# A change to a kernel

A Trainium2 kernel in raw Bass. Each change is traced through the code before it is run; then its result is given, and at the end why.

## The inputs

From the reference program:

~~~python
kernel_name = 'mk_flamingo_gated_d1_seqx_r2_c97a7b'
~~~

The reference program's inputs, by name, type and shape:

~~~text
x: float32 [8, 224, 512]
ctx_1024: float32 [8, 750, 512]
mask_Bx1xSxS2_ik0: int32 [8, 1, 224, 750]
g_xattn: float32 [1]
g_ffn: float32 [1]
L0_xattn_W_q: float32 [512, 512]
L0_xattn_W_k: float32 [512, 512]
L0_xattn_W_v: float32 [512, 512]
L0_xattn_W_o: float32 [512, 512]
L0_ffn_gate_w: float32 [8, 512]
L0_ffn_w_gate: float32 [8, 2048, 512]
L0_ffn_w_up: float32 [8, 2048, 512]
L0_ffn_w_down: float32 [8, 512, 2048]
~~~

## The kernel

This version passes the check below. Parts that the changes do not touch are left out, as marked.

~~~python
from contextlib import ExitStack
from dataclasses import dataclass
import concourse.bass as bass
from concourse import mybir
F32 = mybir.dt.float32
F32R = mybir.dt.float32r
BF16 = mybir.dt.bfloat16
I32 = mybir.dt.int32
U32 = mybir.dt.uint32
ALU = mybir.AluOpType
ACT = mybir.ActivationFunctionType
AX_X = mybir.AxisListType.X
ds = bass.ds
B, S, D = 8, 224, 512
S2 = 750
H, DK = 16, 32
E, I = 8, 2048
TOPK = S // E * 2
P = 128
DC = D // P
QP, QC = 112, S // 112
KP, KC = 125, S2 // 125
KN = 376
SK = 2 * KN
HG, NG = 4, H // 4
VH = 8
VT = KC // 2
PAIR = 2 * S
# ... lines 29 to 31 left out
SLOTS = B * TOPK
RP, RG = 2 * TOPK, B // 2
IC = I // P
UNIT = 2 * DC * P
GU, DU = IC, IC // 2
# ... lines 37 to 42 stand in the diff
E_OVER = HG + 1
FREE_TILES = 2 * HG - E_OVER
C_ID = 0
C_COS = C_ID + P
C_SIN = C_COS + S
C_SEL = C_SIN + S
C_EVEN = C_SEL + RG * E
C_ODD = C_EVEN + 1
C_BASE = C_ODD + 1
C_END = C_BASE + 1
BE = B * E
ROTATE = [(d + DK // 2) % DK for d in range(DK)]
def after(eng, sem, value):
# ... lines 56 to 61 stand in the diff
    v_out: object
    k_split: list
    e_t: list
    c_raw: list
    ks: object
    q_hi: object
    q_lo: object
    x_t: object
    xn: object
    xT: object
    q_rot: object
    q_cos: object
    qs: object
    mq: object
    stats: object
    mv: object
    var: object
    rstd: object
    minus_half: object
    wq: object
    wq_in: object
    x_in: object
    mq_done: object
    ahead_step: object
    mv_done: list
    var_done: object
    rstd_done: list
    xn_done: object
    ahead_made: object
    ahead_free: object
    qrot_done: object
    qsin_done: object
    qsum_done: object
    qhi_done: object
    qlo_done: object
# ... lines 97 to 100 left out
def program(nc, ctxT, x, maskq, wk, wv, wq, wo, gatew, gx, gf, wstream, consts, rotations, out):
    kd = nc.dram_tensor("k_split", (B, NG, 2, P, SK), F32, kind="Internal").ap()
    vd = nc.dram_tensor("v_rows", (B, 2, KP, KC * VH * DK), F32, kind="Internal").ap()
    xn_rows = nc.dram_tensor("xn_rows", (B * S, D), F32, kind="Internal").ap()
    out_rows = out.rearrange("b s d -> (b s) d")
    with ExitStack() as top:
        def sem(name):
            return top.enter_context(nc.semaphore(name))
        def sb(stack, name, shape, dt=F32):
            return stack.enter_context(nc.sbuf_tensor(name, shape, dt))
        def ps(stack, name, shape, dt=F32):
            return stack.enter_context(nc.psum_tensor(name, shape, dt))
        cst = sb(top, "cst", [P, C_END])
        ident = cst[:, C_ID:C_ID + P]
        cos, sin = cst[:, C_COS:C_COS + S], cst[:, C_SIN:C_SIN + S]
# ... lines 116 to 122 stand in the diff
            with ExitStack() as early:
                v_out = sb(early, "v_out", [KP, 2, KC, VH * DK])
                k_split = [sb(early, f"k_split{j}", [P, 2, SK], F32R) for j in range(2)]
            e_t = [sb(mid, f"e_t{j}", [KP, KC // 2, PAIR]) for j in range(E_OVER)]
# ... lines 127 to 141 stand in the diff
                ahead_step=sem("ahead_step"), mv_done=[sem(f"mv_done{j}") for j in range(2)], var_done=sem("var_done"),
                rstd_done=[sem(f"rstd_done{j}") for j in range(2)], xn_done=sem("xn_done"), ahead_made=sem("ahead_made"),
                ahead_free=sem("ahead_free"), qrot_done=sem("qrot_done"), qsin_done=sem("qsin_done"), qsum_done=sem("qsum_done"),
                qhi_done=sem("qhi_done"), qlo_done=sem("qlo_done"), qs_in=[sem(f"qs_in{j}") for j in range(NG)],
                ks_in=[sem(f"ks_in{j}") for j in range(KSLOTS // 2)], k_stored=[sem(f"k_stored{j}") for j in range(2)],
# ... lines 147 to 154 stand in the diff
        w_hi = sb(st, "w_hi", [P, 2, DC, D], F32R)
        w_lo = sb(st, "w_lo", [P, 2, DC, D], F32R)
        graw = sb(st, "graw", [P, 2])
        rot = sb(st, "rot", [P, 2, SK])
        cos, sin = rot[:, 0], rot[:, 1]
        c_hi = [sb(st, f"c_hi{j}", [P, DC, SK], F32R) for j in range(2)]
        c_lo = [sb(st, f"c_lo{j}", [P, DC, SK], F32R) for j in range(2)]
        k_cos = [sb(st, f"k_cos{j}", [P, SK]) for j in range(2)]
        k_rot = [sb(st, f"k_rot{j}", [P, SK]) for j in range(2)]
        x_t, xn, xT, q_rot, q_cos, q_hi, q_lo, qs, mq = (both.x_t, both.xn, both.xT, both.q_rot, both.q_cos, both.q_hi, both.q_lo,
                                                         both.qs, both.mq)
        stats, mv, var, rstd, minus_half, wq_sb = both.stats, both.mv, both.var, both.rstd, both.minus_half, both.wq
        ident, q_cosines, q_sines = cst[:, C_ID:C_ID + P], cst[:, C_COS:C_COS + S], cst[:, C_SIN:C_SIN + S]
        k_ps = [ps(st, f"k_ps{j}", [P, 2, 512]) for j in range(2)]
        v_ps = [ps(st, f"v_ps{j}", [P, 512]) for j in range(VBANKS)]
        q_ps = ps(st, "q_ps", [P, 512])
# ... lines 171 to 192 left out
        with nc.Block() as block:
            @block.sync
            def _(sp):
                def hold(s_, v_):
                    if not (isinstance(v_, int) and v_ <= 0):
                        sp.wait_ge(s_, v_)
                        sp.nop(nofuse=True)
                def load_ctx(i, j):
                    if not (isinstance(i, int) and i == 0):
                        hold(ctx_lo[j], DC * i)
                    sp.dma_start(c_raw[j][:], ctxT[ds(2 * i + j, 1)].rearrange("o p c n -> p (o c) n")).then_inc(ctx_in[j], 16)
                def store_k(i, j, g):
                    hold(klo_done[g % 2], turn(i, j, g) + 1)
                    sp.dma_start(kd[ds(2 * i + j, 1), g].rearrange("o h p n -> p (o h) n"), k_split[g % 2][:].bitcast(F32)).then_inc(k_stored[g % 2], 16)
# ... lines 207 to 223 left out
                def load_x(b):
                    hold(xn_done, QC * b)
                    sp.dma_start(x_t[:], x[b:b + 1].rearrange("o p c n -> p (o c) n")).then_inc(x_in, 16)
# ... lines 227 to 232 left out
                for c in range(DC):
                    sp.dma_start(wraw[:, 0, c], wk[:, c]).then_inc(wk_in[c], 16)
                    sp.dma_start(c_raw[0][:, c], ctxT[0, :, c]).then_inc(ctx0_in[c], 16)
                sp.dma_start(wraw[:, 1], wv).then_inc(wv_in, 16)
                load_ctx(0, 1)
                sp.dma_start(graw[:, 0:1], gx).then_inc(gains_in, 16)
                sp.dma_start(graw[:, 1:2], gf).then_inc(gains_in, 16)
                load_x(0)
                sp.dma_start(mq[:, :, 0:S2].bitcast(I32), maskq[0:1].rearrange("o p c n -> p (o c) n")).then_inc(mq0_in, 16)
                pair(0, False)
                sp.dma_start(wq_sb[:], wq).then_inc(wq_in, 16)
# ... lines 244 to 251 left out
            def _(pool):
                pool.dma_start(rot[:], rotations).then_inc(consts_in, 16)
                pool.dma_start(cst[:], consts).then_inc(consts_in, 16)
                for j in range(2):
                    nc.gpsimd.memset(c_hi[j][:, :, S2:SK].bitcast(F32), 0.0)
                    nc.gpsimd.memset(c_lo[j][:, :, S2:SK].bitcast(F32), 0.0).then_inc(pads_set, 1)
                nc.gpsimd.memset(minus_half[:], -0.5).then_inc(fill_set, 1)
                nc.gpsimd.memset(mq[:, :, S2:SK], MASKED).then_inc(fill_set, 1)
                def hold(s_, v_):
                    pool.wait_ge(s_, v_)
                    pool.nop(nofuse=True)
# ... lines 263 to 283 left out
            def _(act):
                def high_w(k, c):
# ... lines 286 to 289 left out
                    nc.scalar.activation(w_hi[:, k, c], wraw[:, k, c], ACT.Copy).then_inc(wsplit_hi, 1)
                def high_ctx(i, j, c):
# ... lines 292 to 296 left out
                    nc.scalar.activation(c_hi[j][:, c, 0:S2], c_raw[j][:, c, :], ACT.Copy).then_inc(ctx_hi, 1)
                def high_k(i, j, g):
                    act.wait_ge(ksum_done, group(i, j, g) + 1)
                    after(act, k_stored[g % 2], 16 * turn(i, j, g))
                    nc.scalar.activation(k_split[g % 2][:, 0], k_cos[g % 2][:], ACT.Copy).then_inc(khi_done, 1)
                def copy_v(i, j, c):
                    act.wait_ge(v_made[j], KC * i + c + 1)
                    if c % VT == 0:
                        after(act, v_stored[c // VT], 16 * (2 * i + j))
                    nc.scalar.activation(v_out[:, :, c], v_ps[(KC * j + c) % VBANKS][0:KP, :].rearrange("p (a n) -> p a n", a=2),
                                         ACT.Copy).then_inc(v_copied, 1)
                def x_columns(n):
                    act.wait_ge(ahead_made, F_XT + n + 1)
                    nc.scalar.activation(xT[:, n], q_ps[:, 0:2 * S], ACT.Copy).then_inc(ahead_free, 1)
                def high_q():
                    act.wait_ge(qsum_done, 1)
                    nc.scalar.activation(q_hi[:], q_cos[:], ACT.Copy).then_inc(qhi_done, 1)
# ... lines 314 to 332 left out
                nc.scalar.activation(gains[:], graw[:], ACT.Tanh).then_inc(gains_done, 1)
# ... lines 334 to 338 left out
            def _(dve):
                def low_w(k, c):
                    dve.wait_ge(wsplit_hi, DC * k + c + 1)
                    nc.vector.tensor_tensor(w_lo[:, k, c], wraw[:, k, c], w_hi[:, k, c], ALU.subtract).then_inc(wsplit_lo, 1)
                def low_ctx(i, j, c):
                    dve.wait_ge(ctx_hi, 2 * DC * i + DC * j + c + 1)
                    nc.vector.tensor_tensor(c_lo[j][:, c, 0:S2], c_raw[j][:, c, :], c_hi[j][:, c, 0:S2],
                                            ALU.subtract).then_inc(ctx_lo[j], 1)
                def low_k(i, j, g):
                    s = g % 2
                    dve.wait_ge(khi_done, group(i, j, g) + 1)
                    nc.vector.tensor_tensor(k_split[s][:, 1], k_cos[s][:], k_split[s][:, 0], ALU.subtract).then_inc(klo_done[s], 1)
                def rotate(i, j, g, between):
# ... lines 352 to 359 left out
                    nc.vector.tensor_tensor(halves(k_cos[s][:]), raw, halves(cos), ALU.mult).then_inc(k_free[s], 1)
                    dve.wait_ge(krot_done, n + 1)
                    nc.vector.tensor_tensor(k_rot[s][:], k_rot[s][:], sin, ALU.mult).then_inc(ksin_done, 1)
# ... lines 363 to 378 left out
                def norm(b):
# ... lines 380 to 383 left out
                    for c in range(QC):
                        nc.vector.tensor_scalar(xn[:, c], x_t[:, c], mv[:, 0, c, 0:1], rstd[:, 0, c:c + 1],
                                                ALU.subtract, ALU.mult).then_inc(xn_done, 1)
# ... lines 387 to 397 left out
                def low_q():
                    dve.wait_ge(qhi_done, 1)
                    nc.vector.tensor_tensor(q_lo[:], q_cos[:], q_hi[:], ALU.subtract).then_inc(qlo_done, 1)
                def mask_queries():
                    dve.wait_ge(mq0_in, 16)
                    dve.wait_ge(fill_set, 2)
                    nc.vector.tensor_scalar(mq[:, :, 0:S2], mq[:, :, 0:S2].bitcast(I32), 0, MASKED, ALU.is_equal, ALU.mult).then_inc(mq_done, 1)
# ... lines 405 to 433 left out
            def _(pe):
# ... lines 435 to 459 left out
                def turn_x(n):
# ... lines 461 to 464 left out
                    for c in range(2 * n, 2 * n + 2):
                        for qc in range(QC):
                            a = c % 2 * S + qc * QP
                            mm = nc.tensor.transpose(q_ps[:, a:a + QP], xn[:, qc, c * P:c * P + P], ident[0:QP, 0:QP])
                    mm.then_inc(ahead_made, 1)
                def project_q(n):
# ... lines 471 to 473 left out
                    for g in range(2 * n, 2 * n + 2):
                        for c in range(DC):
                            mm = nc.tensor.matmul(q_ps[:, g % 2 * S:g % 2 * S + S], wq_sb[:, c, g * P:g * P + P],
                                                  xT[:, c // 2, c % 2 * S:c % 2 * S + S], start=(c == 0), stop=(c == DC - 1))
                    mm.then_inc(ahead_made, 1)
                def pair(i, first, last):
                    for j in range(2):
                        for g in range(NG):
                            keys(i, j, g, first and j == 0 and g == 0)
                            if first and j == 0 and g == 0:
# ... lines 484 to 490 left out
                        for k in range(NG, KC):
# ... lines 492 to 496 left out
NS = H * QC
NT = H * KC // 2
SR = 4
MLEAD = 3
VPART = KC // (HG - 1)
XLEAD = 2
DVE_TILES = {0: (0, 1, 2), 1: (1,), 2: (1,), 6: (1, 2), 7: (0, 1), 8: (0,), 10: (2,), 11: (1,), 12: (1,), 13: (0,), 14: (0,), 15: (1,)}
DVE_ALL = sum(len(pcs) for pcs in DVE_TILES.values())
R_Y, R_XNT, R_LOGIT, R_USES = 0, 2, 4, 5
ROUNDS = TOPK // 8
# ... lines 507 to 513 stand in the diff
        ks, qs, mq, x_t, xn, xT = both.ks, both.qs, both.mq, both.x_t, both.xn, both.xT
        q_rot, q_cos, q_hi, q_lo = both.q_rot, both.q_cos, both.q_hi, both.q_lo
        stats, mv, var, rstd, minus_half, wq_sb = both.stats, both.mv, both.var, both.rstd, both.minus_half, both.wq
        vs = [sb(st, f"vs{j}", [KP, KC, VH * DK]) for j in range(2)]
        mq_raw = sb(st, "mq_raw", [QP, QC, S2], I32)
        x_res = sb(st, "x_res", [QP, QC, D])
        sm = sb(st, "sm", [QP, SR, QC, SK])
        least, sums = sb(st, "least", [QP, KSLOTS, QC]), sb(st, "sums", [QP, 2, QC, HG])
        parts, spread = sb(st, "parts", [QP, 2, QC * HG]), sb(st, "spread", [QP, 2, QC, P])
        e_t = [sb(st, f"e_t{j}", [KP, KC // 2, PAIR]) for j in range(E_OVER, 2 * HG)] + both.e_t
        c_r, cx = sb(st, "c_r", [P, S]), sb(st, "cx", [P, NG, S])
        x2 = x_res
        x2o, xn2 = sb(st, "x2o", [QP, QC, D]), sb(st, "xn2", [QP, QC, D])
        flags_sb = sb(st, "flags_sb", [QP, 2, 4, QC])
        lg, ex = sb(st, "lg", [QP, QC, E]), sb(st, "ex", [QP, QC, E])
        aff = sb(st, "aff", [QP, QC, B, E])
        lmax, lsum = sb(st, "lmax", [QP, QC]), sb(st, "lsum", [QP, QC])
        aff8 = [sb(st, f"aff8_{j}", [BE, S]) for j in range(2)]
        top_v, top_i = sb(st, "top_v", [BE, TOPK]), sb(st, "top_i", [BE, TOPK], U32)
        m_ps = [ps(st, f"m_ps{j}", [P, 2, 512]) for j in range(QC)]
        t_ps = [ps(st, f"t_ps{j}", [P, 512]) for j in range(2)]
        o_ps, w_ps = ps(st, "o_ps", [P, 512]), ps(st, "w_ps", [P, 512])
# ... lines 536 to 572 left out
        with nc.Block() as block:
            @block.sync
            def _(sp):
                def hold(s_, v_):
                    if v_ > 0:
                        sp.wait_ge(s_, v_)
                        sp.nop(nofuse=True)
                def load_k(b, h):
                    hold(m_made, NS * b + QC * (h + 2 - KSLOTS))
                    g, k, s = h // HG, h % HG, h % KSLOTS
                    for r, part in ((0, 0), (1, 1), (2, 0)):
                        sp.dma_start(ks[r * WAYS:r * WAYS + WAYS, s:s + 2].bitcast(F32),
                                     kd[ds(b, 1), k:k + 2, part, g * DK:g * DK + DK].rearrange("o g d n -> d (o g) n")).then_inc(ks_in[s // 2], 16)
                def load_v(b, a):
                    hold(pv_done, NG * (b - 1) + VH // HG * (a + 1))
                    sp.dma_start(vs[a][:].rearrange("p c n -> p (c n)"),
                                 vd[ds(b, 1), a].rearrange("o p n -> p (o n)")).then_inc(vs_in[a], 16)
                def load_x(b):
                    hold(xn_done, QC * b)
                    sp.dma_start(x_t[:], x[ds(b, 1)].rearrange("o p c n -> p (o c) n")).then_inc(x_in, 16)
                def load_mq(b):
                    hold(mq_done, b)
                    sp.dma_start(mq_raw[:], maskq[ds(b, 1)].rearrange("o p c n -> p (o c) n")).then_inc(mq_in, 16)
                def load_res(b):
                    hold(rest_free, R_USES * b + 1)
                    hold(x2o_done, QC * b)
                    sp.dma_start(x_res[:], x[ds(b, 1)].rearrange("o p c n -> p (o c) n")).then_inc(xres_in, 16)
                def start():
                    for k in range(KC // VT):
                        hold(v_stored[k], 16)
                    load_v(0, 0)
                def body(b, j, first, last):
                    for t in range(0, H, 2):
                        if t + 6 < H:
                            if not first or t + 6 >= KSLOTS:
                                load_k(b, t + 6)
                        elif not last:
                            load_k(b + 1, t + 6 - H)
                        if t == 0 and not last:
                            load_x(b + 2)
                        if t == 0 and not first:
# ... lines 614 to 618 left out
                        if t == 6 and first:
                            sp.dma_start(wo_sb[:], wo).then_inc(att_in, 16)
                            sp.dma_start(gw_sb[:], gatew).then_inc(att_in, 16)
                        if t == 8 and first:
                            for k in range(KC // VT):
                                hold(v_stored[k], 16 * B)
                            for k in range(2):
                                hold(k_stored[k], 16 * B * NG // 2)
                        if t == 12 and not last:
                            load_v(b + 1, 0)
                def end():
# ... lines 630 to 636 stand in the diff
            def _(pool):
                def hold(s_, v_):
                    if v_ > 0:
                        pool.wait_ge(s_, v_)
                        pool.nop(nofuse=True)
                def stack_q(b, g):
                    hold(qlo_done, b + 1)
                    hold(m_made, NS * (b - 1) + QC * (g * HG + HG))
                    for r, part in ((0, q_hi), (1, q_hi), (2, q_lo)):
                        pool.dma_start(qs[r * WAYS:r * WAYS + WAYS, g * HG:g * HG + HG, :].bitcast(F32),
# ... lines 647 to 653 left out
                def sines(b, n):
                    hold(qrot_done, 2 * b + n + 1)
                    rot = q_rot[:, 2 * n:2 * n + 2]
                    nc.gpsimd.tensor_tensor(rot, rot, sin[:, None, 0:S].broadcast_to((P, 2, S)), ALU.mult).then_inc(qsin_done, 1)
# ... lines 658 to 664 left out
                def spread_parts(b, q):
                    hold(parts_done, NG * b + q + 1)
                    hold(r_made, NG * b + q - 1)
                    nc.gpsimd.tensor_copy(spread[:, q % 2].rearrange("p c (r d) -> p (c r) d", r=HG),
                                          parts[:, q % 2, :, None].broadcast_to((QP, QC * HG, DK))).then_inc(spread_done, 1)
                def store_out(b):
                    hold(x2o_done, QC * b + QC)
                    pool.dma_start(out[ds(b, 1)].rearrange("o (c p) n -> p (o c) n", c=QC), x2o[:]).then_inc(out_stored, 16)
                def store_rows(b):
                    hold(xn2_done, QC * b + QC)
                    pool.dma_start(xn_rows.rearrange("(b c p) n -> b p c n", b=B, c=QC)[ds(b, 1)].rearrange("o p c n -> p (o c) n"),
# ... lines 676 to 712 left out
            def _(act):
                def copy_rows(n, free, sems):
                    for s_, v_ in sems:
                        after(act, s_, v_)
                    nc.scalar.activation(xT[:, n], w_ps[:, 0:2 * S], ACT.Copy).then_inc(free, 1)
# ... lines 718 to 721 left out
                def high_q(b):
# ... lines 723 to 725 left out
                    nc.scalar.activation(q_hi[:], q_cos[:], ACT.Copy).then_inc(qhi_done, 1)
                def exp(b, h, qc):
                    act.wait_ge(masked[qc], H * b + h + 1)
# ... lines 729 to 733 left out
                def empty(b, h, pc):
# ... lines 735 to 737 left out
                    nc.scalar.activation(e_t[h % (2 * HG)][:, pc], t_ps[tile_of(b, h, pc) % 2][0:KP, 0:PAIR], ACT.Copy).then_inc(t_act, 1)
                def copy_parts(b, q):
                    act.wait_ge(r_made, NG * b + q + 1)
                    nc.scalar.activation(c_r[:], o_ps[:, S:PAIR], ACT.Copy).then_inc(r_copied, 1)
# ... lines 742 to 744 left out
                def early_stores():
                    for k in range(KC // VT):
# ... lines 747 to 753 left out
                def body(b, j, first, last):
                    for t in range(H):
                        def next_exp(qc):
                            if t + XLEAD < H:
                                exp(b, t + XLEAD, qc)
                            elif not last:
                                exp(b + 1, t + XLEAD - H, qc)
                        if first and t == FREE_TILES:
                            early_stores()
                        for pc in range(KC // 2):
# ... lines 764 to 767 left out
                        if t % HG == 0:
                            if t >= HG:
                                copy_parts(b, t // HG - 1)
                            elif not first:
# ... lines 772 to 777 left out
                        if not first:
                            if t in (11, 13):
                                x2_columns(b - 1, t // 2 - 5)
                            if t == 15:
# ... lines 782 to 787 stand in the diff
            @block.vector
            def _(dve):
                def hold(s_, v_):
                    if v_ > 0:
                        dve.wait_ge(s_, v_)
                        dve.nop(nofuse=True)
# ... lines 794 to 805 left out
                def norm(b, which, src, dst, s_):
                    dve.wait_ge(rstd_done[which], b + 1)
                    dve.wait_ge(mv_done[which], b + 1)
                    for c in range(QC):
                        nc.vector.tensor_scalar(dst[:, c], src[:, c], mv[:, which, c, 0:1], rstd[:, which, c:c + 1],
                                                ALU.subtract, ALU.mult).then_inc(s_, 1)
                def mask_queries(b):
                    dve.wait_ge(mq_in, 16 * b)
                    for qc in range(QC):
                        after(dve, masked[qc], H * b)
                    nc.vector.tensor_scalar(mq[:, :, 0:S2], mq_raw[:], 0, MASKED, ALU.is_equal, ALU.mult).then_inc(mq_done, 1)
                def mask_scores(b, h, qc):
# ... lines 818 to 820 left out
                    hold(t_made, tile_of(b, h - SR, KC // 2 - 1) + 1)
                    nc.vector.tensor_tensor_reduce(sm[:, h % SR, qc].rearrange("p (a n) -> p a n", a=2), m_ps[qc][0:QP, :, 0:KN],
                                                   mq[:, qc].rearrange("p (a n) -> p a n", a=2), -SCALE, 3e38, ALU.add, ALU.min,
                                                   least[:, h % KSLOTS, qc:qc + 1]).then_inc(masked[qc], 1)
                def empty(b, h, pc):
# ... lines 826 to 828 left out
                    nc.vector.tensor_copy(e_t[h % (2 * HG)][:, pc], t_ps[tile_of(b, h, pc) % 2][0:KP, 0:PAIR]).then_inc(t_dve, 1)
                def invert(b, q):
                    for qc in range(QC):
                        dve.wait_ge(exp_done[qc], H * b + HG * q + HG)
# ... lines 833 to 840 left out
                def turn_q(b, n):
# ... lines 842 to 848 left out
                    nc.vector.tensor_tensor(turned, raw, cos[:, None, 0:S].broadcast_to((P, 2, S)), ALU.mult).then_inc(ahead_free, 1)
# ... lines 850 to 853 left out
                def low_q(b):
                    dve.wait_ge(qhi_done, b + 1)
                    nc.vector.tensor_tensor(q_lo[:], q_cos[:], q_hi[:], ALU.subtract).then_inc(qlo_done, 1)
                def flags(b, j):
                    flag = flags_sb[:, j]
                    after(dve, x2o_done, QC * (b - 1))
                    for qc in range(QC):
                        dve.wait_ge(masked[qc], H * b + KSLOTS + 1)
# ... lines 862 to 866 left out
                def residual(b, c, src):
                    dve.wait_ge(xres_in, 16 * b + 16)
                    dve.wait_ge(rest_made, R_USES * b + R_Y + c + 1)
                    nc.vector.scalar_tensor_tensor(out=x2[:, c], in0=src, scalar=gains[0:QP, 0:1], in1=x_res[:, c],
# ... lines 871 to 874 left out
                def logits(b):
                    dve.wait_ge(rest_made, R_USES * b + R_LOGIT + 1)
                    nc.vector.tensor_copy(lg[:], w_ps[0:QP, 0:QC * E].rearrange("p (c e) -> p c e", c=QC)).then_inc(rest_free, 1)
                    dve.wait_ge(rest_free, R_USES * b + R_LOGIT + 2)
                    done(nc.vector.tensor_reduce(lmax[:], lg[:], AX_X, ALU.max), soft_step, SOFT * b + 1)
                    nc.vector.tensor_tensor(lg[:], lg[:], lmax[:].rearrange("p (c o) -> p c o", o=1).broadcast_to((QP, QC, E)), ALU.subtract).then_inc(lsub_done, 1)
                def affinity(b, j):
# ... lines 882 to 885 left out
                    done(nc.vector.tensor_tensor(ex[:], ex[:], lsum[:].rearrange("p (c o) -> p c o", o=1).broadcast_to((QP, QC, E)), ALU.mult), soft_step, SOFT * b + 4)
                    for c in range(QC):
                        nc.vector.tensor_scalar(aff[:, c, ds(b, 1), :].rearrange("p o e -> p (o e)"), ex[:, c], flag[:, 1, c:c + 1], None,
                                                ALU.add).then_inc(aff_done, 1)
                def rounds():
# ... lines 891 to 896 left out
                        nc.vector.max_index(i8, v8, aff8[r % 2][:])
                        done(nc.vector.match_replace(aff8[(r + 1) % 2][:], v8, aff8[r % 2][:], -8.0), soft_step, SOFT * B + 2 + 2 * r, alone=True)
                    for k, col in enumerate((C_EVEN, C_ODD)):
                        half = cst[0:BE, col:col + 1]
# ... lines 901 to 906 stand in the diff
                        for qc in range(QC):
                            mask_scores(0, h, qc)
                def early_stores():
                    for k in range(KC // VT):
# ... lines 911 to 913 left out
                def next_moments(b):
                    dve.wait_ge(x_in, 16 * (b + 1))
                    dve.wait_ge(xn_done, QC * b)
                    moments(b, 0, x_t)
                def next_norm(b):
                    dve.wait_ge(ahead_made, F_USES * b)
                    norm(b, 0, x_t, xn, xn_done)
                def body(b, j, first, last):
                    for t in range(H):
                        if t % HG == 0:
                            if t >= 2 * HG:
                                normalise(b, t // HG - 2)
                            elif not first:
                                normalise(b - 1, t // HG + 2)
                        if first and t == FREE_TILES:
                            early_stores()
                        for pc in range(KC // 2):
                            if on_dve(t, pc):
                                empty(b, t, pc)
                        if not last and t + MLEAD == H:
                            mask_queries(b + 1)
                        for qc in range(QC):
                            if t + MLEAD < H:
                                mask_scores(b, t + MLEAD, qc)
                            elif not last:
                                mask_scores(b + 1, t + MLEAD - H, qc)
# ... lines 940 to 954 left out
                        if not first:
                            if t in (5, 7):
                                residual(b - 1, t // 2 - 2, w_ps[0:QP, :])
# ... lines 958 to 967 left out
                def end():
                    b = B - 1
                    normalise(b, NG - 2)
                    affinity(b - 1, (b - 1) % 2)
                    normalise(b, NG - 1)
                    for c in range(QC):
                        residual(b, c, m_ps[c][0:QP, 0, :])
# ... lines 975 to 983 stand in the diff
                every_batch(start, body, end)
            @block.tensor
            def _(pe):
                def turn(src, n, s_):
                    for c in range(2 * n, 2 * n + 2):
                        for qc in range(QC):
                            a = c % 2 * S + qc * QP
                            mm = nc.tensor.transpose(w_ps[:, a:a + QP], src[:, qc, c * P:c * P + P], ident[0:QP, 0:QP])
                    mm.then_inc(s_, 1)
                def turn_x(b, n):
# ... lines 994 to 998 left out
                    turn(xn, n, ahead_made)
                def project_q(b, n, k):
# ... lines 1001 to 1003 left out
                    for c in range(DC):
                        mm = nc.tensor.matmul(w_ps[:, k * S:k * S + S], wq_sb[:, c, g * P:g * P + P],
                                              xT[:, c // 2, c % 2 * S:c % 2 * S + S], start=(c == 0), stop=(c == DC - 1))
                    if k == 1:
                        mm.then_inc(ahead_made, 1)
                def project_out(b, qc, k, last):
# ... lines 1010 to 1015 left out
                    for q in range(NG // 2 * k, NG // 2 * k + NG // 2):
                        mm = nc.tensor.matmul(w_ps[0:QP, :], cx[:, q, qc * QP:qc * QP + QP], wo_sb[:, q, :],
# ... lines 1018 to 1020 left out
                def project_last(qc, quads):
                    b = B - 1
                    if quads[0] == 0:
                        pe.wait_ge(masked[qc], H * B)
# ... lines 1025 to 1070 left out
                def turn_rows(b, h, pc):
                    if pc == 0:
                        for qc in range(QC):
                            pe.wait_ge(exp_done[qc], H * b + h + 1)
# ... lines 1075 to 1109 left out
                def body(b, j, first, last):
                    for t in range(H):
# ... lines 1112 to 1143 left out
                        if not first:
# ... lines 1145 to 1153 left out
                        if last and t >= H - QC:
                            project_last(t - (H - QC), (0, 1))
                def end():
# ... lines 1157 to 1160 left out
                    for part in range(HG - 1):
                        values(b, NG - 1, part)
                    for qc in range(QC):
                        project_last(qc, (3,))
                    turn_last()
# ... lines 1166 to 1190 stand in the diff
        gathered, x_turned, xhi_done, xlo_done = sem("gathered"), sem("x_turned"), sem("xhi_done"), sem("xlo_done")
        silu_done, hid_done = sem("silu_done"), [sem(f"hid_done{j}") for j in range(2)]
        hhi_done, hlo_done = sem("hhi_done"), sem("hlo_done")
        cols_act, cols_dve, y_turned = sem("cols_act"), sem("cols_dve"), sem("y_turned")
        y_act, y_dve, scattered = sem("y_act"), sem("y_dve"), sem("scattered")
        def ahead(e, u):
            return (e, u + LEAD) if u + LEAD < NU else (e + 1, u + LEAD - NU)
        def raw_uses(e, u):
            return NU // NRAW * e + u // NRAW
        with nc.Block() as block:
            @block.sync
            def _(sp):
                def hold(s_, v_):
                    sp.wait_ge(s_, v_)
                    sp.nop(nofuse=True)
                def load(e, u):
                    s = u % NRAW
# ... lines 1208 to 1213 stand in the diff
                    for u in range(NU):
                        load(e, u)
            @block.gpsimd
            def _(pool):
                def hold(s_, v_):
                    if not (isinstance(v_, int) and v_ <= 0):
# ... lines 1220 to 1229 stand in the diff
                    hold(scattered, 16 * RG * e)
                    nc.gpsimd.tensor_copy(scatter_i[:], idx_t[:, ds(e, 1), :].rearrange("p o g -> p (o g)")).then_inc(sidx_done, 1)
                    hold(sidx_done, e + 1)
                    hold(y_act, RG // 2 * (e + 1))
                    hold(y_dve, RG // 2 * (e + 1))
# ... lines 1235 to 1241 stand in the diff
                with pool.Fori(1, E - 1) as e:
                    gather(e + 1)
                    scatter(e)
                scatter(E - 1)
                pool.wait_ge(scattered, 16 * RG * E)
            @block.scalar
            def _(act):
                def split_w(e, u):
                    s = u % NRAW
                    act.wait_ge(w_in[s], 16 * (raw_uses(e, u) + 1))
                    after(act, w_used, NU * e + u - NRAW + 1)
                    nc.scalar.activation(w_hi[s][:], w_raw[s][:], ACT.Copy).then_inc(whi_done, 1)
                def split_x(e):
                    act.wait_ge(x_turned, e + 1)
                    for c in range(DC):
                        nc.scalar.activation(xs_hi[:, c], gu_ps[c][:, 0:SLOTS], ACT.Copy).then_inc(xhi_done, 1)
                def scale_rows(e):
                    act.wait_ge(y_turned, e + 1)
                    act.nop(nofuse=True)
                    for g in range(RG // 2):
                        nc.scalar.activation(y_sb[:, g], y_ps[g][0:RP, :], ACT.Copy,
                                             scale=gate_t[:, ds(e, 1), g:g + 1].rearrange("p o g -> p (o g)")).then_inc(y_act, 1)
                def expert(e, first, last):
                    for u in range(NU):
                        if not (last and u + LEAD >= NU):
                            split_w(*ahead(e, u))
                        if u < GU:
                            act.wait_ge(w_used, NU * e + u + 1)
                            nc.scalar.activation(silu[u % 2][:], gu_ps[u % 2 * 2][:, 0:SLOTS], ACT.Silu).then_inc(silu_done, 1)
                            act.wait_ge(hid_done[u % 2], GU // 2 * e + u // 2 + 1)
                            nc.scalar.activation(h_hi[:, u], hid[u % 2][:], ACT.Copy).then_inc(hhi_done, 1)
                        if u == 3 and not first:
                            scale_rows(e - 1)
                        if u == GU + 1 and not last:
                            split_x(e + 1)
                    after(act, y_turned, e)
                    after(act, scattered, 16 * RG * e)
# ... lines 1279 to 1286 stand in the diff
                with act.Fori(1, E - 1) as e:
                    expert(e, False, False)
                expert(E - 1, False, True)
                scale_rows(E - 1)
            @block.vector
            def _(dve):
                def split_w(e, u):
                    s = u % NRAW
                    dve.wait_ge(whi_done, NU * e + u + 1)
                    nc.vector.tensor_tensor(w_lo[s][:], w_raw[s][:], w_hi[s][:], ALU.subtract).then_inc(wlo_done[s], 1)
                def split_x(e):
                    for c in range(DC):
                        dve.wait_ge(xhi_done, DC * e + c + 1)
                        nc.vector.tensor_tensor(xs_lo[:, c], gu_ps[c][:, 0:SLOTS], xs_hi[:, c], ALU.subtract).then_inc(xlo_done, 1)
                def scale_rows(e):
                    dve.wait_ge(y_turned, e + 1)
                    for g in range(RG // 2, RG):
                        nc.vector.tensor_scalar(y_sb[:, g], y_ps[g][0:RP, :], gate_t[:, ds(e, 1), g:g + 1].rearrange("p o g -> p (o g)"),
                                                None, ALU.mult).then_inc(y_dve, 1)
                def expert(e, first, last):
                    for u in range(NU):
                        if not (last and u + LEAD >= NU):
                            split_w(*ahead(e, u))
                        if u < GU:
                            dve.wait_ge(silu_done, GU * e + u + 1)
                            nc.vector.tensor_tensor(hid[u % 2][:], silu[u % 2][:], gu_ps[u % 2 * 2 + 1][:, 0:SLOTS],
                                                    ALU.mult).then_inc(hid_done[u % 2], 1)
                            dve.wait_ge(hhi_done, GU * e + u + 1)
                            nc.vector.tensor_tensor(h_lo[:, u], hid[u % 2][:], h_hi[:, u], ALU.subtract).then_inc(hlo_done, 1)
                        if u == 3 and not first:
                            scale_rows(e - 1)
                        if u == GU + 1 and not last:
                            split_x(e + 1)
                    after(dve, y_turned, e)
                    after(dve, scattered, 16 * RG * e)
                    dve.wait_ge(w_used, NU * (e + 1))
# ... lines 1323 to 1334 stand in the diff
                with dve.Fori(1, E - 1) as e:
                    expert(e, False, False)
                expert(E - 1, False, True)
                scale_rows(E - 1)
            @block.tensor
            def _(pe):
                def turn_rows(e):
                    pe.wait_ge(gathered, 16 * RG * (e + 1))
                    for c in range(DC):
                        for g in range(RG):
                            mm = nc.tensor.transpose(gu_ps[c][:, g * RP:g * RP + RP], xg[:, g, c * P:c * P + P], ident[0:RP, 0:RP])
                    mm.then_inc(x_turned, 1)
                def gate_up(e, u):
                    s = u % NRAW
                    pe.wait_ge(wlo_done[s], raw_uses(e, u) + 1)
# ... lines 1350 to 1352 left out
                    for k in range(2):
                        o = gu_ps[u % 2 * 2 + k][:, 0:SLOTS]
                        for c in range(DC):
                            w = slice((k * DC + c) * P, (k * DC + c + 1) * P)
                            nc.tensor.matmul(o, w_hi[s][:, w], xs_hi[:, c], start=(c == 0), stop=False)
                            nc.tensor.matmul(o, w_hi[s][:, w], xs_lo[:, c], start=False, stop=False)
                            mm = nc.tensor.matmul(o, w_lo[s][:, w], xs_hi[:, c], start=False, stop=(c == DC - 1))
                    mm.then_inc(w_used, 1)
                def down(e, v):
                    s = (GU + v) % NRAW
                    pe.wait_ge(wlo_done[s], raw_uses(e, GU + v) + 1)
                    pe.wait_ge(hlo_done, GU * e + 2 * v + 2)
                    if v == 0:
                        after(pe, y_act, RG // 2 * e)
                        after(pe, y_dve, RG // 2 * e)
                    for k in range(2):
                        i = 2 * v + k
                        for d in range(DC):
                            o, w = y_ps[d][:, 0:SLOTS], slice(k * D + d * P, k * D + d * P + P)
                            nc.tensor.matmul(o, w_hi[s][:, w], h_hi[:, i], start=(i == 0), stop=False)
                            nc.tensor.matmul(o, w_hi[s][:, w], h_lo[:, i], start=False, stop=False)
# ... lines 1374 to 1397 left out
                pe.wait_ge(idx_ready, 1)
# ... lines 1399 to 1404 left out
def kernel(x, ctx_1024, mask_Bx1xSxS2_ik0, g_xattn, g_ffn, L0_xattn_W_q, L0_xattn_W_k, L0_xattn_W_v, L0_xattn_W_o,
# ... lines 1406 to 1434 left out
    wstream = np.empty((E, NU, P, UNIT), f)
# ... lines 1436 to 1452 left out
~~~

## The check

Each version is built for the chip and then run in the instruction-level simulator with its race detector on. The run must end, and the outputs must be finite and agree with the reference within bounds. A version can fail by a data race, a semaphore race, a deadlock, NaN or inf, wrong values, a read of memory that it has not written, or a refusal by the build. The simulator fills memory that was never written with NaN and refuses most reads of bytes that still belong to an earlier tile. The race detector takes semaphore waits and drains, with what follows from them, as order. Queue order serves between TensorE's matmuls and transposes, except in the row-tile case below; on another engine it does not order a compute instruction's write after an earlier compute instruction's read, whatever the distance. It also counts as data races, when nothing orders them, two engines on one PSUM bank and 32-partition quadrant, reads included; two matmuls from different row tiles of one tiling mode into one bank and quadrant; and two Pool instructions in which different Q7 cores both read or both write the same 16 partitions, the cores being counted from each operand's start partition. A wait on an engine's compute instruction covers its earlier compute instructions. Most reads of SBUF or PSUM bytes last written under another tensor's name are refused, padding included.

## Change 1, to the kernel above

~~~diff
--- before.py
+++ after.py
@@ -37,6 +37,7 @@
 NU = GU + DU
 NRAW = 4
 LEAD = 3
+FIRST = 2 * (B // 2) * D + DC * SLOTS + 2 * SLOTS + (2 * E + 2) * (B // 2)
 WAYS = 32
 KSLOTS = 2 * HG
 VBANKS = 3
@@ -56,6 +57,14 @@
     if not (isinstance(value, int) and value <= 0):
         eng.wait_ge(sem, value)
 F_XT, F_Q, F_USES = 0, 2, 4
+@dataclass
+class First:
+    w_raw: object
+    w_hi: object
+    w_lo: object
+    w_in: object
+    whi_done: object
+    wlo_done: object
 @dataclass
 class Both:
     wraw: object
@@ -116,7 +125,6 @@
         gate_all = sb(top, "gate_all", [BE, 2, TOPK])
         row_all = sb(top, "row_all", [BE, 2, TOPK])
         gains = sb(top, "gains", [P, 2])
-        w_in = [sem(f"w_in{j}") for j in range(NRAW)]
         with ExitStack() as mid:
             with ExitStack() as early:
                 wraw = sb(early, "wraw", [P, 2, DC, D])
@@ -127,15 +135,20 @@
             with ExitStack() as early:
                 c_raw = [sb(early, f"c_raw{j}", [P, DC, S2]) for j in range(2)]
             with ExitStack() as late:
-                sb(late, "below", [P, IC * SLOTS - E_OVER * (KC // 2) * PAIR])
-                w_raw = [sb(late, f"w_raw{j}", [P, UNIT]) for j in range(NRAW)]
+                sb(late, "below", [P, FIRST - E_OVER * (KC // 2) * PAIR])
+                first = First(
+                    w_raw=[sb(late, f"w_raw{j}", [P, UNIT]) for j in range(NRAW)],
+                    w_hi=[sb(late, f"ws_hi{j}", [P, UNIT], F32R) for j in range(NRAW)],
+                    w_lo=[sb(late, f"ws_lo{j}", [P, UNIT], F32R) for j in range(NRAW)],
+                    w_in=[sem(f"w_in{j}") for j in range(NRAW)], whi_done=sem("whi_done"),
+                    wlo_done=[sem(f"wlo_done{j}") for j in range(NRAW)])
             ks = sb(mid, "ks", [3 * WAYS, KSLOTS, SK], F32R)
             q_hi, q_lo = sb(mid, "q_hi", [P, NG, S], F32R), sb(mid, "q_lo", [P, NG, S], F32R)
             both = Both(
                 wraw=wraw, v_out=v_out, k_split=k_split, e_t=e_t, c_raw=c_raw, ks=ks, q_hi=q_hi, q_lo=q_lo,
-                x_t=sb(mid, "x_t", [QP, QC, D]), xn=sb(mid, "xn", [QP, QC, D]), xT=sb(mid, "xT", [P, 2, 2 * S]),
+                x_t=sb(mid, "x_t", [QP, QC, D]), xn=sb(mid, "xn", [QP, QC, D]),
                 q_rot=sb(mid, "q_rot", [P, NG, S]), q_cos=sb(mid, "q_cos", [P, NG, S]),
-                qs=sb(mid, "qs", [3 * WAYS, H, S], F32R), mq=sb(mid, "mq", [QP, QC, SK]),
+                qs=sb(mid, "qs", [3 * WAYS, H, S], F32R), xT=sb(mid, "xT", [P, 2, 2 * S]), mq=sb(mid, "mq", [QP, QC, SK]),
                 stats=sb(mid, "stats", [QP, QC, 6]), mv=sb(mid, "mv", [QP, 2, QC, 2]), var=sb(mid, "var", [QP, 2, QC]),
                 rstd=sb(mid, "rstd", [QP, 2, QC]), minus_half=sb(mid, "minus_half", [QP, QC]), wq=sb(mid, "wq_sb", [P, DC, D]),
                 wq_in=sem("wq_in"), x_in=sem("x_in"), mq_done=sem("mq_done"),
@@ -147,8 +160,8 @@
                 v_stored=[sem(f"v_stored{k}") for k in range(KC // VT)])
             project_context(nc, sem, sb, ps, both, ctxT, wk, wv, wq, x, maskq, gx, gf, consts, rotations, kd, vd, cst, gains)
             attend(nc, sem, sb, ps, both, x, maskq, wo, gatew, kd, vd, xn_rows, out, cst, ident,
-                   cos, sin, gains, gate_all, row_all, wstream, w_raw, w_in)
-        experts(nc, sem, sb, ps, w_raw, w_in, wstream, xn_rows, out_rows, cst, ident, gains, gate_all, row_all)
+                   cos, sin, gains, gate_all, row_all, wstream, first)
+        experts(nc, sem, sb, ps, first, wstream, xn_rows, out_rows, cst, ident, gains, gate_all, row_all)
 def project_context(nc, sem, sb, ps, both, ctxT, wk, wv, wq, x, maskq, gx, gf, consts, rotations, kd, vd, cst, gains):
     with ExitStack() as st:
         wraw, c_raw, k_split, v_out = both.wraw, both.c_raw, both.k_split, both.v_out
@@ -507,7 +520,7 @@
 def head_of(turn):
     return HG * (turn % HG) + turn // HG
 def attend(nc, sem, sb, ps, both, x, maskq, wo, gatew, kd, vd, xn_rows, out, cst, ident,
-           cos, sin, gains, gate_all, row_all, wstream, w_raw, w_in):
+           cos, sin, gains, gate_all, row_all, wstream, first):
     with ExitStack() as st:
         wo_sb = sb(st, "wo_sb", [P, DC, D])
         gw_sb = sb(st, "gw_sb", [P, DC, E])
@@ -630,7 +643,7 @@
                     load_res(B - 1)
                     hold(m_made, NS * B)
                     for u in range(NRAW):
-                        sp.dma_start(w_raw[u][:], wstream[u]).then_inc(w_in[u], 16)
+                        sp.dma_start(first.w_raw[u][:], wstream[u]).then_inc(first.w_in[u], 16)
                     sp.wait_ge(x_in, 16 * (B + 1))
                 every_batch(start, body, end)
             @block.gpsimd
@@ -782,6 +795,9 @@
                                 logit_exp(b - 1)
                 def end():
                     copy_parts(B - 1, NG - 1)
+                    for u in range(LEAD):
+                        act.wait_ge(first.w_in[u], 16)
+                        nc.scalar.activation(first.w_hi[u][:], first.w_raw[u][:], ACT.Copy).then_inc(first.whi_done, 1)
                     x2_columns(B - 1, 0)
                     logit_exp(B - 1)
                 every_batch(start, body, end)
@@ -901,6 +917,9 @@
                         nc.vector.tensor_scalar(gate_all[:, k], top_v[:], half, None, ALU.mult)
                         nc.vector.tensor_scalar(row_all[:, k], top_i[:], cst[0:BE, C_BASE:C_BASE + 1], half, ALU.add, ALU.mult)
                 SOFT = 4
+                def low_w(u):
+                    dve.wait_ge(first.whi_done, u + 1)
+                    nc.vector.tensor_tensor(first.w_lo[u][:], first.w_raw[u][:], first.w_hi[u][:], ALU.subtract).then_inc(first.wlo_done[u], 1)
                 def start():
                     nc.vector.memset(flags_sb[:], 0.0).then_inc(rest_free, 1)
                     for h in range(MLEAD):
@@ -975,9 +994,12 @@
                     dve.wait_ge(rest_free, R_USES * b + R_Y + 3)
                     dve.nop(nofuse=True)
                     moments(b, 1, x2)
+                    low_w(0)
                     norm_2(b)
+                    low_w(1)
                     dve.wait_ge(rest_made, R_USES * b + R_XNT + 2)
                     nc.vector.tensor_copy(xT[:, 1], m_ps[1][:, 1, 0:2 * S]).then_inc(rest_free, 1)
+                    low_w(2)
                     logits(b)
                     affinity(b, b % 2)
                     rounds()
@@ -1166,25 +1188,22 @@
                     logits(b)
                     turn_affinity()
                 every_batch(start, body, end)
-def experts(nc, sem, sb, ps, w_raw, w_in, wstream, xn_rows, out_rows, cst, ident, gains, gate_all, row_all):
+def experts(nc, sem, sb, ps, first, wstream, xn_rows, out_rows, cst, ident, gains, gate_all, row_all):
     with ExitStack() as st:
-        h_hi = sb(st, "h_hi", [P, IC, SLOTS], F32R)
-        sb(st, "w_raw_place", [P, NRAW, UNIT])
-        w_hi = [sb(st, f"ws_hi{j}", [P, UNIT], F32R) for j in range(NRAW)]
-        w_lo = [sb(st, f"ws_lo{j}", [P, UNIT], F32R) for j in range(NRAW)]
+        xg, y_sb = sb(st, "xg", [RP, RG, D]), sb(st, "y_sb", [RP, RG, D])
+        y_cols = sb(st, "y_cols", [P, DC, SLOTS])
+        silu = [sb(st, f"silu{j}", [P, SLOTS]) for j in range(2)]
         gate_t = sb(st, "gate_t", [RP, E, RG])
         idx_t = sb(st, "idx_t", [RP, E, RG], U32)
         gather_i, scatter_i = sb(st, "gather_i", [RP, RG], U32), sb(st, "scatter_i", [RP, RG], U32)
-        xg = sb(st, "xg", [RP, RG, D])
+        sb(st, "first_place", [P, 3 * NRAW, UNIT])
+        w_raw, w_hi, w_lo = first.w_raw, first.w_hi, first.w_lo
         xs_hi, xs_lo = sb(st, "xs_hi", [P, DC, SLOTS], F32R), sb(st, "xs_lo", [P, DC, SLOTS], F32R)
-        silu = [sb(st, f"silu{j}", [P, SLOTS]) for j in range(2)]
         hid = [sb(st, f"hid{j}", [P, SLOTS]) for j in range(2)]
-        h_lo = sb(st, "h_lo", [P, IC, SLOTS], F32R)
-        y_cols = sb(st, "y_cols", [P, DC, SLOTS])
-        y_sb = sb(st, "y_sb", [RP, RG, D])
+        h_hi, h_lo = sb(st, "h_hi", [P, IC, SLOTS], F32R), sb(st, "h_lo", [P, IC, SLOTS], F32R)
         gu_ps = [ps(st, f"gu_ps{j}", [P, 512]) for j in range(4)]
         y_ps = [ps(st, f"y_ps{j}", [P, 512]) for j in range(RG)]
-        whi_done, wlo_done = sem("whi_done"), [sem(f"wlo_done{j}") for j in range(NRAW)]
+        w_in, whi_done, wlo_done = first.w_in, first.whi_done, first.wlo_done
         w_used = sem("w_used")
         turned, gates_ready, idx_ready = sem("turned"), sem("gates_ready"), sem("idx_ready")
         gidx_done, sidx_done = sem("gidx_done"), sem("sidx_done")
@@ -1208,6 +1227,7 @@
                     if not (isinstance(e, int) and u < NRAW):
                         hold(wlo_done[s], raw_uses(e, u))
                     sp.dma_start(w_raw[s][:], wstream[ds(NU * e + u, 1)].rearrange("o p n -> p (o n)")).then_inc(w_in[s], 16)
+                hold(gathered, 16 * RG)
                 for u in range(NRAW, NU):
                     load(0, u)
                 with sp.Fori(1, E) as e:
@@ -1220,10 +1240,14 @@
                         pool.wait_ge(s_, v_)
                         pool.nop(nofuse=True)
                 def gather(e):
-                    hold(x_turned, e)
-                    hold(gathered, 16 * RG * e)
-                    nc.gpsimd.tensor_copy(gather_i[:], idx_t[:, ds(e, 1), :].rearrange("p o g -> p (o g)")).then_inc(gidx_done, 1)
-                    hold(gidx_done, e + 1)
+                    if isinstance(e, int) and e == 0:
+                        hold(gidx_done, 1)
+                    else:
+                        hold(x_turned, e)
+                        hold(gathered, 16 * RG * e)
+                        hold(idx_ready, 1)
+                        nc.gpsimd.tensor_copy(gather_i[:], idx_t[:, ds(e, 1), :].rearrange("p o g -> p (o g)")).then_inc(gidx_done, 1)
+                        hold(gidx_done, e + 1)
                     for g in range(RG):
                         pool.indirect_dma_start(xg[:, g, :], None, xn_rows, bass.IndirectOffsetOnAxis(gather_i[:, g:g + 1], 0)).then_inc(gathered, 16)
                 def scatter(e):
@@ -1235,7 +1259,6 @@
                     for g in range(RG):
                         pool.indirect_dma_start(out_rows, bass.IndirectOffsetOnAxis(scatter_i[:, g:g + 1], 0), y_sb[:, g, :], None,
                                                 compute_op=ALU.add).then_inc(scattered, 16)
-                pool.wait_ge(idx_ready, 1)
                 gather(0)
                 gather(1)
                 scatter(0)
@@ -1279,8 +1302,6 @@
                     act.wait_ge(w_used, NU * (e + 1))
                     for d in range(DC // 2):
                         nc.scalar.activation(y_cols[:, d], y_ps[d][:, 0:SLOTS], ACT.Copy).then_inc(cols_act, 1)
-                for u in range(LEAD):
-                    split_w(0, u)
                 split_x(0)
                 act.wait_ge(gates_ready, 1)
                 expert(0, True, False)
@@ -1323,12 +1344,12 @@
                     for d in range(DC // 2, DC):
                         nc.vector.tensor_copy(y_cols[:, d], y_ps[d][:, 0:SLOTS]).then_inc(cols_dve, 1)
                 dve.wait_ge(turned, 1)
+                nc.vector.tensor_copy(gather_i[:], gu_ps[0][0:RP, RG * E:2 * RG * E].rearrange("p (g e) -> p g e", g=RG)[:, :, 0:1]
+                                      .rearrange("p g o -> p (g o)")).then_inc(gidx_done, 1)
                 nc.vector.tensor_scalar(gate_t[:].rearrange("p e g -> p g e"), gu_ps[0][0:RP, 0:RG * E].rearrange("p (g e) -> p g e", g=RG),
                                         gains[0:RP, 1:2], None, ALU.mult).then_inc(gates_ready, 1)
                 nc.vector.tensor_copy(idx_t[:].rearrange("p e g -> p g e"),
                                       gu_ps[0][0:RP, RG * E:2 * RG * E].rearrange("p (g e) -> p g e", g=RG)).then_inc(idx_ready, 1)
-                for u in range(LEAD):
-                    split_w(0, u)
                 split_x(0)
                 dve.wait_ge(gates_ready, 1)
                 expert(0, True, False)
~~~

### Trace

1. Hunks in order.
 - `FIRST` is added.
 - Dataclass `First` is added.
 - `w_in` leaves the top level.
 - The `late` stack now holds `below`, `w_raw`, `ws_hi` and `ws_lo`. `xT` moves behind `qs`.
 - Signatures pass `first`.
 - SP end of `attend` loads through `first.w_raw` and `first.w_in`.
 - ACT end adds three copies into `first.w_hi`.
 - DVE adds `low_w` and calls it three times in `end`.
 - `experts` reorders its SBUF and takes the weights and semaphores from `first`.
 - SP adds `hold(gathered, 16 * RG)`.
 - Pool `gather(0)` uses a DVE-written `gather_i`, and the `idx_ready` wait moves inside `gather`.
 - The ACT and DVE prologue splits go. DVE adds the `gather_i` copy.

2. Sizes, in fp32 elements. TOPK=56, SLOTS=448, RG=4, IC=16, UNIT=1024, NU=24. `FIRST` = 4096+1792+896+72 = 6856. The five `e_t` tiles take 5·3·448 = 6720, so `below` is 136, which is positive. The prefix in `experts` is `xg` 2048, `y_sb` 2048, `y_cols` 1792, `silu` 896, `gate_t` 32, `idx_t` 32, `gather_i` 4, `scatter_i` 4, in all 6856. The place of 12·1024 therefore lies exactly on `first` if `sbuf_tensor` packs with no padding. With 32-byte rounding the 16-byte `gather_i` would push `scatter_i` onto `w_raw[0]`. The printed lines do not state a rounding, so this stays a small open risk. All pieces but the two index tensors are multiples of 32 bytes.

3. Overlap in `mid`, counted from the end of `e_t`: `ks` 0–6016, `q_hi` –6912, `q_lo` –7808, `x_t` –8832, `xn` –9856, `q_rot` –10752, `q_cos` –11648, `qs` –15232, then `xT`. `first`: `w_raw` 136–4232, `w_hi` 4232–8328, `w_lo` 8328–12424. Those written in `attend`: `w_raw[0..3]` 136–4232 over `ks`; `w_hi[0..2]` 4232–7304 over `ks`, `q_hi`, `q_lo`; `w_lo[0..2]` 8328–11400 over `x_t`, `xn`, `q_rot`, `q_cos`. `xT`, still live in `end`, lies above 12424. `w_lo[3]`, which touches `qs`, is written only in `experts`.

4. Do `w_raw` and `w_hi` overwrite live `ks` or `q_hi`? SP does `hold(m_made, NS * B)` before the weight DMAs, and ACT waits `first.w_in[u]` at 16, each semaphore having one DMA. All score matmuls are then complete. They had to wait for the `ks` and `qs` loads, and the `qs` loads are the DMAs that read `q_hi` and `q_lo`. PE's waits are in lines left out, but the data flow demands them. `load_k(b + 1, ...)` is under `not last`. The DVE read of `q_hi` in `low_q(B-1)` precedes `qlo_done`, which the stacking DMAs waited for. These close.

5. Is `w_lo[0]` ordered against uses of `x_t` and `xn`? Queue order does not cover a DVE write after a DVE read. The chain is `whi_done` from ACT, from `w_in`, from SP after `m_made`. The last score matmuls reuse `m_ps`, so they follow a `masked` increment of DVE in the last batch, later than any ahead work. That wait covers the earlier DVE norms, and the `q_rot` and `q_cos` readers with them. Pool's `sines` finishes before the sum that feeds `q_hi`. PE's `turn_x` reads precede its own last `m_made`.

6. The load into `x_t` needs more care. `load_x(b + 2)` for b up to 6 issues batch 8, and SP waits `x_in` at 16·(B+1) = 144 only after issuing the weights. A wait for 144 on DVE would order this DMA before `w_lo[0]`. DVE has `next_moments(b)` with `dve.wait_ge(x_in, 16 * (b + 1))`; called with b = 8 it waits 144. The call is in lines left out. `project_context` has `norm(b)` with a parameter while `low_q()` and `high_q()` have none, which fits norms of batches 0 and 1 there and of b+2 in each body. `load_x(b + 2)` at t = 0 holding `xn_done` at QC·(b+2) fits as well: batch b+1 is already normed. Under that reading batch 8 is awaited in body 6. No printed line contradicts it.

7. Deadlock in `end`? ACT finishes `copy_parts(B-1, 3)`, which needs `normalise(b, NG - 2)`; DVE issues that before `low_w(0)`. Then ACT waits `w_in[0]`; SP needs `load_res(B-1)`, whose `rest_free` and `x2o_done` counts belong to batch B-2, and `m_made` 256 from the body. Nothing there needs `x2_columns(B - 1, 0)`. DVE's `low_w(0)` waits `whi_done` ≥ 1, `low_w(1)` ≥ 2, `low_w(2)` ≥ 3, all given by ACT before `x2_columns`. No cycle.

8. Counts across the blocks. After `attend`, `w_in[0..3]` = 16 each, `whi_done` = 3, `wlo_done[0..2]` = 1. In `experts` at u=0, `ahead(0,0)` = (0,3): ACT waits `w_in[3]` ≥ 16, `whi_done` becomes 4, and DVE waits 4. `gate_up(0,0)` waits `wlo_done[0]` ≥ 1, which holds. SP `load(0,4)` holds `wlo_done[0]` ≥ 1, also met. A middle one, (0,8), needs `wlo_done[0]` ≥ 2, produced by the split of unit 4. The last unit of the last expert is unchanged.

9. New `gather_i` path. DVE waits `turned`, copies the e = 0 column to U32, and increments `gidx_done` to 1; Pool waits 1 and starts four DMAs. `gather(1)` waits `x_turned` 1, `gathered` 64 and `idx_ready` 1, rewrites `gather_i` and waits 2. The Pool increment follows the DVE one by wait, so the count is not ambiguous. One PSUM input and an SBUF output are legal on DVE, and the cast matches the one for `idx_t`. `rearrange("p g o -> p (g o)")` merges a stride-8 dim with an inner dim of one; it is a valid [8, 4] pattern, though the builder's treatment is not printed.

10. Can PE overwrite `gu_ps[0]` while DVE still reads it, as `gathered` can now arrive early? `pe.wait_ge(idx_ready, 1)` remains before the left-out calls, and that increment is on the last of the three DVE reads. `scatter(0)` reads `idx_t` after `gather(1)` held `idx_ready`.

11. SP's `hold(gathered, 64)` needs only `gather(0)`, which depends on no unit above 3. `gather(1)` increments only after Pool saw 64, so the wait is exact. `xg` over former `e_t` is written after the block boundary. The weights are read under the names that wrote them.

12. Weighing: no certain fault is found. The riskiest new access is `low_w(0)` over `x_t`, closed for reads by `hold(m_made, NS * B)` and for the surplus load by the `x_in` wait in `next_moments`, its call unseen. Packing of `gather_i` and the size-one rearrange are lesser risks. The forecast is a pass, with a data race as the main alternative.

Verdict before the run: it passes the check (chance of passing: 78 in 100).

### Result

The version failed with a data race.

~~~text
RaceCondition: Single-core race (core 0)
WRITE(scatter_i) without proper synchronization with prior op WRITE(w_raw0) that updates w_in0 to 32, but this WRITE only waited on w_in0 >= 16. The prior op is SDMA packets on HWDGE queue of SP (qSPDynamicHW) engines 0,1,2,3,4,5,6,7,8,9,10,11,12,13,14,15 (#306 on engine 0).
Prior Instruction I-11438 :  SP DMACopy out=[dt.float32@w_raw0_set:[[1024, 128], [1, 1024]]] in=[dt.float32@wstream_set+524288:[[1024, 128], [1, 1024]]] queue=qSPDynamicHW mode=Copy oob_is_err=True cce_op=AluOpType.bypass single_packet=False ant_dge_precooked=True  update:S[w_in0]+=16
Current Instruction I-11768 :  PL TensorCopy out=[dt.uint32@scatter_i_set:[[4, 112], [1, 4]]] in=[dt.uint32@idx_t_set:[[32, 112], [1, 4]]]  update:S[sidx_done]++1
~~~

## Trying a fix

Step 2 found it: the allocator rounds up. The 16-byte `gather_i` occupies 32 bytes, so `scatter_i` starts at element 6856, the start of `w_raw0`. Pool waited only for `w_in0` at 16; the unit 4 load reaches 32. `FIRST` must match the padded prefix, or exclude these two small tensors.

~~~diff
--- before.py
+++ after.py
@@ -38,5 +38,5 @@
 NRAW = 4
 LEAD = 3
-FIRST = 2 * (B // 2) * D + DC * SLOTS + 2 * SLOTS + (2 * E + 2) * (B // 2)
+FIRST = 2 * (B // 2) * D + DC * SLOTS + 2 * SLOTS + 2 * E * (B // 2)
 WAYS = 32
 KSLOTS = 2 * HG
@@ -1196,6 +1196,6 @@
         gate_t = sb(st, "gate_t", [RP, E, RG])
         idx_t = sb(st, "idx_t", [RP, E, RG], U32)
+        sb(st, "first_place", [P, 3 * NRAW, UNIT])
         gather_i, scatter_i = sb(st, "gather_i", [RP, RG], U32), sb(st, "scatter_i", [RP, RG], U32)
-        sb(st, "first_place", [P, 3 * NRAW, UNIT])
         w_raw, w_hi, w_lo = first.w_raw, first.w_hi, first.w_lo
         xs_hi, xs_lo = sb(st, "xs_hi", [P, DC, SLOTS], F32R), sb(st, "xs_lo", [P, DC, SLOTS], F32R)
~~~

The prefix becomes 2048 + 2048 + 1792 + 896 + 32 + 32 = 6848 elements, every piece a multiple of 128 bytes, and `below` becomes 128. `first_place` then coincides with the twelve weight tensors, and the two index tensors lie above them. The weights move down by 8 elements, still clear of `xT`. No count changes and the space total does not grow. A second fault later in `experts`, hidden until now, is the remaining risk. Chance of passing: 86 in 100.

The patched version passed the check.

The pass confirms that `scatter_i` no longer shares bytes with `w_raw[0]`; it was not run on a chip. The patch cures the fault, adds no wait and gives up no overlap. Two wordings go too far. "occupies 32 bytes" is likely, not shown: no address is printed, and a coarser rounding would fit too. "`FIRST` must match the padded prefix, or exclude these two small tensors" names too few ways: a larger `FIRST` with an equally enlarged place would also serve.

## Why change 1 failed

The rule that decides is that a DMA's write and a Pool write to the same bytes must be ordered by semaphore waits or drains, with what follows from them, whatever the tensors are called; it comes from the check. The DMA page of the Trainium skill likewise offers only the completion semaphore as order. Before the change only `h_hi`, 7168 floats, stood before `w_raw_place`, so no small tensor came ahead. A chip would be harmed by this layout: a later weight load can replace scatter row indices, or the index write can damage weights.

The trace in hindsight. Step 2 had the fault in hand: "With 32-byte rounding the 16-byte `gather_i` would push `scatter_i` onto `w_raw[0]`." It then left this as "a small open risk", and step 12 ranked it below the `x_t` reuse. Exact packing was preferred without any printed support.

The printed code showed how fragile the layout was. `FIRST` leaves zero slack, and the two index tensors, the only pieces of the prefix that are not multiples of 32 bytes, stand directly before the place. Following the conditional one step further leads to `load(0, 4)` and to the Pool copy into `scatter_i`, neither of which waits for the other: the copy stands before `hold(y_act, RG // 2 * (e + 1))`. The patched version puts both index tensors behind the place, where their rounding cannot move it.

Step 11 checked SP's new hold for progress and the weights for names, but not what shares their bytes. The main alternative named, a race of `low_w(0)` over `x_t`, is not the pair in the message.

The unpadded sizes of step 2 and the semaphore values of step 8 stand.

To carry over. When tensors of one scope are placed over another scope's by a hand-computed sum, add the sizes again with each tensor rounded up, above all the small ones that are not a multiple of 32 bytes. If the rounded sum exceeds the room left by the hand-computed one, follow the accesses to the bytes that would then overlap.
